# A change to a kernel

A Trainium2 kernel in raw Bass. Each change is traced through the code before it is run; then its result is given, and at the end why.

## The inputs

From the reference program:

~~~python
kernel_name = 'mk_dlrm_tower_d1_rec_r8_0af57e'
~~~

The reference program's inputs, by name, type and shape:

~~~text
r_bottom_mlp_out: float32 [2048, 128]
ids: int32 [2048, 27]
tbl_0: float32 [1000, 128]
tbl_1: float32 [12500, 128]
tbl_2: float32 [1250, 128]
tbl_3: float32 [125000, 128]
tbl_4: float32 [1000, 128]
tbl_5: float32 [12500, 128]
tbl_6: float32 [1250, 128]
tbl_7: float32 [1250, 128]
tbl_8: float32 [1000, 128]
tbl_9: float32 [12500, 128]
tbl_10: float32 [12500, 128]
tbl_11: float32 [12500, 128]
tbl_12: float32 [1000, 128]
tbl_13: float32 [1250, 128]
tbl_14: float32 [1000, 128]
tbl_15: float32 [1000, 128]
tbl_16: float32 [12500, 128]
tbl_17: float32 [12500, 128]
tbl_18: float32 [1250, 128]
tbl_19: float32 [12500, 128]
tbl_20: float32 [1250, 128]
tbl_21: float32 [1250, 128]
tbl_22: float32 [1250, 128]
tbl_23: float32 [1000, 128]
tbl_24: float32 [1250, 128]
tbl_25: float32 [1250, 128]
tbl_26: float32 [1000, 128]
W_top1: float32 [607, 512]
b_top1: float32 [512]
W_top2: float32 [512, 256]
b_top2: float32 [256]
W_top3: float32 [256, 1]
~~~

## The kernel

This version passes the check below.

~~~python
import concourse.bass as bass
from concourse import mybir
from contextlib import ExitStack
B = 2048
F = 27
D = 128
VOCAB = [1000, 12500, 1250, 125000, 1000, 12500, 1250, 1250, 1000, 12500, 12500, 12500, 1000, 1250,
         1000, 1000, 12500, 12500, 1250, 12500, 1250, 1250, 1250, 1000, 1250, 1250, 1000]
N1, N2 = 512, 256
PAIRS = F * (F - 1) // 2
ONE_HOT = 7
SMALL = min(VOCAB)
ONE_HOT_TABLES = [f for f in range(F) if VOCAB[f] == SMALL][-ONE_HOT:]
GATHERED_TABLES = [f for f in range(F) if f not in ONE_HOT_TABLES]
GATHERED = len(GATHERED_TABLES)
ORDER = GATHERED_TABLES + ONE_HOT_TABLES
TILE = 256
TILES = B // TILE
HALF = 128
CHUNKS = 8
ROWS = SMALL // CHUNKS
PARTS = 2
MASKS = 4
STAGES = 3
PAD = 32
GRAM_ROWS = 3 * PAD + F - 1
PACK = 4
SET = 32
SETS = HALF // SET
GROUP = 4
X_CHUNKS = 3
WEIGHT_LOADS = 6 + X_CHUNKS
def spread(count, most):
    n = -(-count // most)
    sizes = [count // n + (i < count % n) for i in range(n)]
    return [(sum(sizes[:i]), size) for i, size in enumerate(sizes)]
def fills_of_tile():
    gathers = [[("gather", h, f, n) for f, n in spread(GATHERED, GROUP)] for h in range(2)]
    lookups = [("mask", 0, f, n) for f, n in spread(ONE_HOT, 2)]
    if len(lookups) % 2:
        _, _, f, n = lookups.pop()
        lookups += [("mask", 0, f, 1), ("mask", 0, f + 1, 1)]
    return lookups, gathers[0], gathers[1]
LOOKUPS, HALF0, HALF1 = fills_of_tile()
G0, G1, FILLS = len(LOOKUPS), len(LOOKUPS) + len(HALF0), len(LOOKUPS) + 2 * len(HALF0)
assert FILLS % 2 == 0
PER_BANK = FILLS // 2
BLOCKS = [(F - X_CHUNKS - 3 * r, F - 1 - 3 * r) for r in range(-(-(F - 1) // X_CHUNKS))]
BLOCK_ROW = [sum(n for _, n in BLOCKS[:r]) for r in range(len(BLOCKS))]
X_ROWS = [sum(n for i, n in BLOCKS if i + c > 0) for c in range(X_CHUNKS)]
assert max(X_ROWS) <= 128
def build(nc, tables, idx_d, hot_ids_d, bottom_d, w1_d, wa_d, wb_d, b1_d, w2_d, b2_d, w3_d, ident_d, rowid_d, out_d):
    fp32, f32r, fp16, i32 = mybir.dt.float32, mybir.dt.float32r, mybir.dt.float16, mybir.dt.int32
    ALU = mybir.AluOpType
    ACT = mybir.ActivationFunctionType
    ctx = ExitStack()
    with ctx:
        def sb(name, shape, dt):
            return ctx.enter_context(nc.sbuf_tensor(name, shape, dt))
        def ps(name, shape):
            return ctx.enter_context(nc.psum_tensor(name, shape, fp32))
        def sem(name):
            return ctx.enter_context(nc.semaphore(name))
        idx = sb("idx", [128, 4, GATHERED], i32)
        rows = sb("rows", [128, 2, GATHERED * D], fp32)
        eT = sb("eT", [128, TILE, PAD], fp32)
        pairs = sb("pairs", [128, (F - 1) * TILE], fp32)
        stage = pairs[:, 0:STAGES * CHUNKS * D].rearrange("p (s n) -> p s n", s=STAGES)
        x = sb("x", [128, X_CHUNKS + 1, TILE], fp32)
        parts = sb("parts", [128, ONE_HOT, PARTS, CHUNKS * D], f32r)
        mask = sb("mask", [128, MASKS, CHUNKS, TILE], f32r)
        hot_i = sb("hot_i", [128, ONE_HOT, TILE], i32)
        hot_f = sb("hot_f", [128, ONE_HOT, TILE], fp16)
        rowid = sb("rowid", [128, CHUNKS], fp32)
        ident = sb("ident", [128, 128], fp32)
        w1 = sb("w1", [128, X_CHUNKS + 1, N1], fp32)
        wb = sb("wb", [128, N1], fp32)
        w2 = sb("w2", [128, N1 // 128, N2], fp32)
        w3 = sb("w3", [128, N2 // 128], fp32)
        b1 = sb("b1", [128, N1 // 128], fp32)
        b2 = sb("b2", [128, N2 // 128], fp32)
        h1 = sb("h1", [128, N1 // 128, TILE], fp32)
        h2 = sb("h2", [128, N2 // 128, TILE], fp32)
        y = sb("y", [1, TILE], fp32)
        col_bank = [ps(f"col_bank{b}", [128, 512]) for b in range(2)]
        gram_bank = [ps(f"gram_bank{b}", [128, SET // PACK, 128]) for b in range(2)]
        mlp_bank = [ps(f"mlp_bank{b}", [128, 2, TILE]) for b in range(2)]
        idx_loaded = [sem(f"idx_loaded{s}") for s in range(4)]
        gathered = [sem(f"gathered{h}") for h in range(2)]
        half_transposed = [sem(f"half_transposed{h}") for h in range(2)]
        rowid_loaded = sem("rowid_loaded")
        ident_loaded = sem("ident_loaded")
        weights_loaded = sem("weights_loaded")
        w1_summed = sem("w1_summed")
        pads_cleared = sem("pads_cleared")
        table_loaded = [sem(f"table_loaded{s}") for s in range(STAGES)]
        high_made = sem("high_made")
        low_made = sem("low_made")
        hot_ids_loaded = sem("hot_ids_loaded")
        hot_ids_cast = sem("hot_ids_cast")
        masks_made = sem("masks_made")
        looked_up = sem("looked_up")
        col_full = [sem(f"col_full{b}") for b in range(2)]
        col_copied = [sem(f"col_copied{b}") for b in range(2)]
        gram_full = [sem(f"gram_full{b}") for b in range(2)]
        gram_copied = [sem(f"gram_copied{b}") for b in range(2)]
        x_loaded = [sem(f"x_loaded{h}") for h in range(2)]
        bottom_loaded = sem("bottom_loaded")
        l1_full = sem("l1_full")
        h1_made = sem("h1_made")
        l2_full = sem("l2_full")
        h2_made = sem("h2_made")
        l3_full = sem("l3_full")
        y_made = sem("y_made")
        y_stored = sem("y_stored")
        def columns_of(group):
            kind, h, f, n = group
            if kind == "mask":
                return eT[:, :, GATHERED + f:GATHERED + f + n].rearrange("p s f -> p f s")
            return eT[:, h * HALF:(h + 1) * HALF, f:f + n].rearrange("p s f -> p f s")
        def filled(b, group):
            width = TILE if group[0] == "mask" else HALF
            return col_bank[b][:, 0:group[3] * width].rearrange("p (f s) -> p f s", f=group[3])
        def pairs_of(h, s, j):
            first = h * HALF + s * SET
            return pairs[0:F - 1, :].rearrange("p (g s) -> p s g", s=TILE)[:, first + j:first + SET:PACK, :]
        def gram_of(b, j):
            return gram_bank[b][PAD * j:PAD * j + F - 1, :, j * (F - 1):(j + 1) * (F - 1)]
        counted = [[g for g in range(G0, FILLS) if g not in (G1 - 1, FILLS - 1) and g % 2 == b] for b in range(2)]
        def fill_signal(t, g, group):
            kind, h, f, n = group
            if kind == "mask":
                return looked_up, t * ONE_HOT + (f + n)
            if g in (G1 - 1, FILLS - 1):
                return half_transposed[h], t + 2
            return col_full[g % 2], t * len(counted[g % 2]) + (counted[g % 2].index(g) + 1)
        block = ctx.enter_context(nc.Block())
        @block.gpsimd
        def _(pool):
            for h in range(2):
                pool.sem_inc(half_transposed[h], 1)
            with pool.Fori(0, TILES // 2) as u:
                for par in range(2):
                    for h in range(2):
                        pool.wait_ge(idx_loaded[2 * par + h], u * 16 + 16)
                        pool.wait_ge(half_transposed[h], u * 2 + (par + 1))
                        pool.nop(nofuse=True)
                        for n, f in enumerate(GATHERED_TABLES):
                            pool.indirect_dma_start(
                                out=rows[:, h, n * D:(n + 1) * D], out_offset=None, in_=tables[f],
                                in_offset=bass.IndirectOffsetOnAxis(ap=idx[:, 2 * par + h, n:n + 1], axis=0),
                            ).then_inc(gathered[h], 16)
        @block.sync
        def _(sp):
            def load_idx(t, slot):
                sp.dma_start(idx[:, slot, :], idx_d[bass.ds(t * 2 + slot % 2, 1)].rearrange("a p f -> (a p) f"))\
                    .then_inc(idx_loaded[slot], 16)
            def load_hot_ids(t):
                src = hot_ids_d[bass.ds(t, 1)].rearrange("a k s -> a (k s)").broadcast_to([128, ONE_HOT * TILE])
                sp.dma_start(hot_i[:, :, :].rearrange("p k s -> p (k s)"), src).then_inc(hot_ids_loaded, 16)
            def load_bottom(t):
                sp.dma_start(x[:, X_CHUNKS, :], bottom_d[:, bass.ds(t * TILE, TILE)]).then_inc(bottom_loaded, 16)
            def load_x(t, h):
                for b in range(2):
                    sp.wait_ge(gram_copied[b], t * SETS + (h + 1) * SETS // 2)
                for (i, n), row in zip(BLOCKS, BLOCK_ROW):
                    c = max(0, 1 - i)
                    src = pairs[0:n, (i + c - 1) * TILE:(i + X_CHUNKS - 1) * TILE].rearrange("p (c s) -> p c s", s=TILE)
                    sp.dma_start(x[row:row + n, c:X_CHUNKS, h * HALF:(h + 1) * HALF],
                                 src[:, :, h * HALF:(h + 1) * HALF]).then_inc(x_loaded[h], 16)
            def store_y(n, at, size):
                sp.wait_ge(y_made, n + 1)
                sp.dma_start(out_d[:, bass.ds(at, size)], y[0:1, 0:size]).then_inc(y_stored, 16)
            load_idx(0, 0)
            sp.dma_start(stage[0:ROWS, 0, :], tables[ONE_HOT_TABLES[0]].rearrange("(p c) d -> p (c d)", c=CHUNKS))\
                .then_inc(table_loaded[0], 16)
            load_hot_ids(0)
            sp.dma_start(rowid[:, :], rowid_d).then_inc(rowid_loaded, 16)
            for k, f in enumerate(ONE_HOT_TABLES):
                if k == STAGES:
                    sp.dma_start(ident[:, :], ident_d).then_inc(ident_loaded, 16)
                    for slot in range(1, 4):
                        load_idx(slot // 2, slot)
                if k >= STAGES:
                    sp.wait_ge(low_made, k - STAGES + 1)
                if k > 0:
                    sp.dma_start(stage[0:ROWS, k % STAGES, :], tables[f].rearrange("(p c) d -> p (c d)", c=CHUNKS))\
                        .then_inc(table_loaded[k % STAGES], 16)
            sp.dma_start(w1[:, X_CHUNKS, :], wa_d).then_inc(weights_loaded, 16)
            sp.dma_start(wb[:, :], wb_d).then_inc(weights_loaded, 16)
            for c in range(X_CHUNKS):
                sp.dma_start(w1[0:X_ROWS[c], c, :], w1_d[0:X_ROWS[c], c * N1:(c + 1) * N1]).then_inc(weights_loaded, 16)
            sp.dma_start(w2[:, :, :], w2_d.rearrange("(c p) n -> p c n", p=128)).then_inc(weights_loaded, 16)
            sp.dma_start(w3[:, :], w3_d).then_inc(weights_loaded, 16)
            sp.dma_start(b1[:, :], b1_d).then_inc(weights_loaded, 16)
            sp.dma_start(b2[:, :], b2_d).then_inc(weights_loaded, 16)
            sp.wait_ge(hot_ids_cast, 1)
            load_hot_ids(1)
            load_bottom(0)
            load_x(0, 0)
            load_x(0, 1)
            load_idx(2, 0)
            load_idx(2, 1)
            def tile(t, next_ids, next_slots):
                if next_ids:
                    sp.wait_ge(hot_ids_cast, t + 1)
                    load_hot_ids(t + 1)
                sp.wait_ge(l1_full, t * 2)
                load_bottom(t)
                load_x(t, 0)
                load_x(t, 1)
                store_y(t - 1, (t - 1) * TILE, TILE)
                for slot in next_slots:
                    load_idx(t + 2, slot)
            with sp.Fori(0, (TILES - 4) // 2) as u:
                tile(u * 2 + 1, True, (2, 3))
                tile(u * 2 + 2, True, (0, 1))
            tile(TILES - 3, True, (2, 3))
            tile(TILES - 2, True, ())
            tile(TILES - 1, False, ())
            store_y(TILES - 1, B - TILE, HALF)
            store_y(TILES, B - HALF, HALF)
            sp.wait_ge(y_stored, 16 * (TILES + 1))
        @block.scalar
        def _(act):
            def cast_ids(t):
                act.wait_ge(hot_ids_loaded, t * 16 + 16)
                act.wait_ge(masks_made, t * ONE_HOT)
                nc.scalar.activation(hot_f[:, :, :], hot_i[:, :, :], ACT.Copy).then_inc(hot_ids_cast, 1)
            def make_high(k):
                act.wait_ge(table_loaded[k % STAGES], 16 * (k // STAGES) + 16)
                nc.scalar.activation(parts[0:ROWS, k, 0, :], stage[0:ROWS, k % STAGES, :], ACT.Copy).then_inc(high_made, 1)
            def copy_columns(t, first, groups):
                for g, group in enumerate(groups, first):
                    if g % 2 == 1:
                        act.wait_ge(*fill_signal(t, g, group))
                        nc.scalar.activation(columns_of(group), filled(1, group), ACT.Copy).then_inc(col_copied[1], 1)
            def copy_pairs(t, h, later):
                if later:
                    act.wait_ge(x_loaded[h], t * (16 * len(BLOCKS)))
                else:
                    act.wait_ge(low_made, ONE_HOT)
                for s in range(1, SETS, 2):
                    act.wait_ge(gram_full[1], t * SETS + (h * SETS // 2 + s // 2 + 1))
                    for j in range(PACK):
                        last = nc.scalar.activation(pairs_of(h, s, j), gram_of(1, j), ACT.Copy)
                    last.then_inc(gram_copied[1], 1)
            def relu1(n, at, size):
                for b in range(2):
                    act.wait_ge(l1_full, n * 2 + (b + 1))
                    for m in range(2):
                        last = nc.scalar.activation(h1[:, 2 * b + m, at:at + size], mlp_bank[b][:, m, at:at + size],
                                                    ACT.Relu, bias=b1[:, 2 * b + m:2 * b + m + 1])
                    last.then_inc(h1_made, 1)
            def relu2(n, at, size):
                act.wait_ge(l2_full, n + 1)
                for m in range(2):
                    last = nc.scalar.activation(h2[:, m, at:at + size], mlp_bank[0][:, m, at:at + size], ACT.Relu,
                                                bias=b2[:, m:m + 1])
                last.then_inc(h2_made, 1)
            def copy_y(n, size, later):
                act.wait_ge(l3_full, n + 1)
                if later:
                    act.wait_ge(y_stored, n * 16)
                nc.scalar.activation(y[0:1, 0:size], mlp_bank[1][0:1, 0, 0:size], ACT.Copy).then_inc(y_made, 1)
            make_high(0)
            act.wait_ge(hot_ids_loaded, 16)
            nc.scalar.activation(hot_f[:, :, :], hot_i[:, :, :], ACT.Copy).then_inc(hot_ids_cast, 1)
            for k in range(1, ONE_HOT):
                make_high(k)
            copy_columns(0, 0, LOOKUPS)
            copy_columns(0, G0, HALF0)
            cast_ids(1)
            copy_pairs(0, 0, False)
            copy_columns(0, G1, HALF1)
            copy_pairs(0, 1, False)
            act.wait_ge(weights_loaded, 16 * WEIGHT_LOADS)
            def tile(t, y_later):
                copy_columns(t, 0, LOOKUPS)
                copy_columns(t, G0, HALF0)
                cast_ids(t + 1)
                relu1(t - 1, 0, TILE)
                copy_pairs(t, 0, True)
                copy_columns(t, G1, HALF1)
                relu2(t - 1, 0, TILE)
                copy_pairs(t, 1, True)
                copy_y(t - 1, TILE, y_later)
            tile(1, False)
            with act.Fori(2, TILES - 1) as t:
                tile(t, True)
            end = TILES - 1
            copy_columns(end, 0, LOOKUPS)
            copy_columns(end, G0, HALF0)
            relu1(end - 1, 0, TILE)
            copy_pairs(end, 0, True)
            copy_columns(end, G1, HALF1)
            relu2(end - 1, 0, TILE)
            copy_pairs(end, 1, True)
            copy_y(end - 1, TILE, True)
            relu1(end, 0, HALF)
            relu2(end, 0, HALF)
            copy_y(end, HALF, True)
            relu1(end + 1, HALF, HALF)
            relu2(end + 1, HALF, HALF)
            copy_y(end + 1, HALF, True)
        @block.vector
        def _(dve):
            nc.vector.memset(eT[:, :, F:PAD], 0.0).then_inc(pads_cleared, 1)
            def make_mask(t, k, chunks, later=True):
                if chunks[0] == 0:
                    dve.wait_ge(hot_ids_cast, t + 1)
                    if k >= MASKS:
                        dve.wait_ge(looked_up, t * ONE_HOT + (k - MASKS + 1))
                    elif later:
                        before = max(range(k, ONE_HOT, MASKS))
                        dve.wait_ge(looked_up, t * ONE_HOT - (ONE_HOT - before - 1))
                for c in chunks:
                    last = nc.vector.tensor_scalar(mask[0:ROWS, k % MASKS, c, :], hot_f[0:ROWS, k, :],
                                                   rowid[0:ROWS, c:c + 1], None, ALU.is_equal)
                if chunks[-1] == CHUNKS - 1:
                    last.then_inc(masks_made, 1)
            dve.wait_ge(rowid_loaded, 16)
            for k in range(ONE_HOT):
                table = stage[0:ROWS, k % STAGES, :]
                dve.wait_ge(high_made, k + 1)
                nc.vector.tensor_tensor(parts[0:ROWS, k, 1, :], table, parts[0:ROWS, k, 0, :].bitcast(fp32), ALU.subtract)\
                    .then_inc(low_made, 1)
                if k < MASKS:
                    make_mask(0, k, range(CHUNKS), False)
            def copy_columns(t, first, groups, masks_from=ONE_HOT):
                k = masks_from
                for g, group in enumerate(groups, first):
                    if g % 2 == 0:
                        while k < min(ONE_HOT, group[2] + MASKS):
                            make_mask(t, k, range(CHUNKS))
                            k += 1
                        dve.wait_ge(*fill_signal(t, g, group))
                        nc.vector.tensor_copy(columns_of(group), filled(0, group)).then_inc(col_copied[0], 1)
            def copy_pairs(t, h, later, with_masks):
                if later:
                    dve.wait_ge(x_loaded[h], t * (16 * len(BLOCKS)))
                for s in range(0, SETS, 2):
                    dve.wait_ge(gram_full[0], t * SETS + (h * SETS // 2 + s // 2 + 1))
                    for j in range(PACK):
                        last = nc.vector.tensor_copy(pairs_of(h, s, j), gram_of(0, j))
                    last.then_inc(gram_copied[0], 1)
                    if with_masks:
                        make_mask(t + 1, h, range(s * 2, s * 2 + 4))
            def tile(t, later, last):
                copy_columns(t, 0, LOOKUPS, 2 if later else MASKS)
                copy_columns(t, G0, HALF0)
                copy_pairs(t, 0, later, not last)
                copy_columns(t, G1, HALF1)
                copy_pairs(t, 1, later, not last)
            tile(0, False, False)
            dve.wait_ge(weights_loaded, 16 * WEIGHT_LOADS)
            nc.vector.tensor_tensor(w1[:, X_CHUNKS, :], w1[:, X_CHUNKS, :], wb[:, :], ALU.add).then_inc(w1_summed, 1)
            with dve.Fori(1, TILES - 1) as t:
                tile(t, True, False)
            tile(TILES - 1, True, True)
        @block.tensor
        def _(pe):
            def look_up(t, later):
                for g, (_, _, f, n) in enumerate(LOOKUPS):
                    b = g % 2
                    if later or g >= 2:
                        pe.wait_ge(col_copied[b], t * PER_BANK + g // 2)
                    for i in range(n):
                        k = f + i
                        if not later:
                            pe.wait_ge(low_made, k + 1)
                        pe.wait_ge(masks_made, t * ONE_HOT + (k + 1))
                        for c in range(CHUNKS):
                            for part in range(PARTS):
                                last = nc.tensor.matmul(
                                    col_bank[b][:, i * TILE:(i + 1) * TILE], parts[0:ROWS, k, part, c * D:(c + 1) * D],
                                    mask[0:ROWS, k % MASKS, c, :], start=(c == 0 and part == 0),
                                    stop=(c == CHUNKS - 1 and part == PARTS - 1))
                        last.then_inc(looked_up, 1)
            def transpose_rows(t, g, group, first):
                _, h, f, n = group
                if first:
                    pe.wait_ge(gathered[h], t * (16 * GATHERED) + 16 * GATHERED)
                pe.wait_ge(col_copied[g % 2], t * PER_BANK + g // 2)
                for i in range(n):
                    last = nc.tensor.transpose(col_bank[g % 2][:, i * HALF:(i + 1) * HALF],
                                               rows[:, h, (f + i) * D:(f + i + 1) * D], ident[:, :])
                last.then_inc(half_transposed[h] if f + n == GATHERED else col_full[g % 2], 1)
            def transposes(t, g, groups, between):
                for i, group in enumerate(groups):
                    transpose_rows(t, g + i, group, i == 0)
                    if i % 2 == 1 and between:
                        between.pop(0)()
                for step in between:
                    step()
            def multiply_pairs(t, h, later):
                fills = G1 if h == 0 else FILLS
                pe.wait_ge(col_copied[0], t * PER_BANK + (fills + 1) // 2)
                pe.wait_ge(col_copied[1], t * PER_BANK + fills // 2)
                for s in range(SETS):
                    n = h * SETS // 2 + s // 2
                    if later or n > 0:
                        pe.wait_ge(gram_copied[s % 2], t * SETS + n)
                    for q in range(SET // PACK):
                        a = h * HALF + s * SET + q * PACK
                        last = nc.tensor.matmul(
                            gram_bank[s % 2][0:GRAM_ROWS, q, 0:PACK * (F - 1)],
                            eT[:, a:a + PACK, :].rearrange("p s f -> p (s f)")[:, 0:GRAM_ROWS],
                            eT[:, a:a + PACK, 1:F], start=True, stop=True)
                    last.then_inc(gram_full[s % 2], 1)
            def layer1(n, blocks, at, size, later):
                for m in blocks:
                    if m == 2 and later:
                        pe.wait_ge(y_made, n)
                    for c in [X_CHUNKS, *range(X_CHUNKS)]:
                        k = X_ROWS[c] if c < X_CHUNKS else D
                        last = nc.tensor.matmul(mlp_bank[m // 2][:, m % 2, at:at + size], w1[0:k, c, m * 128:(m + 1) * 128],
                                                x[0:k, c, at:at + size], start=(c == X_CHUNKS), stop=(c == X_CHUNKS - 1))
                    if m % 2 == 1:
                        last.then_inc(l1_full, 1)
            def layer2(n, blocks, at, size):
                for m in blocks:
                    if m == 0:
                        pe.wait_ge(h1_made, n * 2 + 2)
                    for c in range(N1 // 128):
                        last = nc.tensor.matmul(mlp_bank[0][:, m, at:at + size], w2[:, c, m * 128:(m + 1) * 128],
                                                h1[:, c, at:at + size], start=(c == 0), stop=(c == N1 // 128 - 1))
                    if m == 1:
                        last.then_inc(l2_full, 1)
            def layer3(n, at, size):
                pe.wait_ge(h2_made, n + 1)
                for c in range(N2 // 128):
                    last = nc.tensor.matmul(mlp_bank[1][0:1, 0, 0:size], w3[:, c:c + 1], h2[:, c, at:at + size],
                                            start=(c == 0), stop=(c == N2 // 128 - 1))
                last.then_inc(l3_full, 1)
            def x_ready(t, halves):
                for h in halves:
                    pe.wait_ge(x_loaded[h], t * (16 * len(BLOCKS)) + 16 * len(BLOCKS))
                pe.wait_ge(bottom_loaded, t * 16 + 16)
            look_up(0, False)
            pe.wait_ge(ident_loaded, 16)
            transposes(0, G0, HALF0, [])
            pe.wait_ge(pads_cleared, 1)
            multiply_pairs(0, 0, False)
            transposes(0, G1, HALF1, [])
            multiply_pairs(0, 1, False)
            pe.wait_ge(weights_loaded, 16 * WEIGHT_LOADS)
            pe.wait_ge(w1_summed, 1)
            def tile(t, l1_later):
                look_up(t, True)
                x_ready(t - 1, range(2))
                transposes(t, G0, HALF0, [lambda m=m: layer1(t - 1, [m], 0, TILE, l1_later) for m in range(4)])
                multiply_pairs(t, 0, True)
                transposes(t, G1, HALF1, [lambda m=m: layer2(t - 1, [m], 0, TILE) for m in range(2)])
                multiply_pairs(t, 1, True)
                layer3(t - 1, 0, TILE)
            tile(1, False)
            with pe.Fori(2, TILES - 1) as t:
                tile(t, True)
            end = TILES - 1
            look_up(end, True)
            x_ready(end - 1, range(2))
            transposes(end, G0, HALF0, [lambda m=m: layer1(end - 1, [m], 0, TILE, True) for m in range(4)])
            multiply_pairs(end, 0, True)
            transposes(end, G1, HALF1, [lambda m=m: layer2(end - 1, [m], 0, TILE) for m in range(2)])
            multiply_pairs(end, 1, True)
            layer3(end - 1, 0, TILE)
            x_ready(end, [0])
            layer1(end, range(4), 0, HALF, True)
            layer2(end, range(2), 0, HALF)
            layer3(end, 0, HALF)
            x_ready(end, [1])
            layer1(end + 1, range(4), HALF, HALF, True)
            layer2(end + 1, range(2), HALF, HALF)
            layer3(end + 1, HALF, HALF)
def kernel(**inputs):
    import numpy as np
    import concourse.bacc as bacc
    from concourse.bass_utils import run_bass_kernel_spmd
    nc = bacc.Bacc("TRN2", target_bir_lowering=False, num_devices=1)
    arrays = {}
    def put(name, a):
        a = np.ascontiguousarray(a)
        arrays[name] = a
        return nc.dram_tensor(name, a.shape, mybir.dt.from_np(a.dtype), kind="ExternalInput").ap()
    ids = np.asarray(inputs["ids"])
    w_top1 = np.asarray(inputs["W_top1"])
    w1_pairs = np.zeros((max(X_ROWS), X_CHUNKS, N1), w_top1.dtype)
    for (first, n), row in zip(BLOCKS, BLOCK_ROW):
        for i in range(max(first, 1), first + X_CHUNKS):
            for j in range(i):
                a, b = max(ORDER[i], ORDER[j]), min(ORDER[i], ORDER[j])
                w1_pairs[row + j, i - first] = w_top1[D + a * (a - 1) // 2 + b]
    tables = [put(f"in_tbl_{f}", inputs[f"tbl_{f}"]) for f in range(F)]
    args = [
        put("in_gather_ids", ids[:, GATHERED_TABLES].reshape(B // HALF, HALF, GATHERED)),
        put("in_hot_ids", ids[:, ONE_HOT_TABLES].reshape(TILES, TILE, ONE_HOT).transpose(0, 2, 1)),
        put("in_bottom", np.asarray(inputs["r_bottom_mlp_out"]).T),
        put("in_w1_pairs", w1_pairs.reshape(-1, X_CHUNKS * N1)),
        put("in_w1_bottom_a", w_top1[0:D]),
        put("in_w1_bottom_b", w_top1[D + PAIRS:]),
        put("in_b1", np.asarray(inputs["b_top1"]).reshape(N1 // 128, 128).T),
        put("in_w2", inputs["W_top2"]),
        put("in_b2", np.asarray(inputs["b_top2"]).reshape(N2 // 128, 128).T),
        put("in_w3", np.asarray(inputs["W_top3"]).reshape(N2 // 128, 128).T),
        put("in_identity", np.eye(128, dtype=np.float32)),
        put("in_row_of_chunk", np.arange(128 * CHUNKS, dtype=np.float32).reshape(128, CHUNKS)),
    ]
    out = nc.dram_tensor("out_y", (1, B), mybir.dt.float32, kind="ExternalOutput").ap()
    build(nc, tables, *args, out)
    r = run_bass_kernel_spmd(nc, [arrays], core_ids=[0])
    return r.results[0]["out_y"].reshape(B, 1)
~~~

## The check

Each version is built for the chip and then run in the instruction-level simulator with its race detector on. The run must end, and the outputs must be finite and agree with the reference within bounds. A version can fail by a data race, a semaphore race, a deadlock, NaN or inf, wrong values, a read of memory that it has not written, or a refusal by the build. The simulator fills memory that was never written with NaN and refuses most reads of bytes that still belong to an earlier tile.

## Change 1, to the kernel above

~~~diff
--- before.py
+++ after.py
@@ -8,7 +8,7 @@
          1000, 1000, 12500, 12500, 1250, 12500, 1250, 1250, 1250, 1000, 1250, 1250, 1000]
 N1, N2 = 512, 256
 PAIRS = F * (F - 1) // 2
-ONE_HOT = 7
+ONE_HOT = 8
 SMALL = min(VOCAB)
 ONE_HOT_TABLES = [f for f in range(F) if VOCAB[f] == SMALL][-ONE_HOT:]
 GATHERED_TABLES = [f for f in range(F) if f not in ONE_HOT_TABLES]
@@ -20,7 +20,7 @@
 CHUNKS = 8
 ROWS = SMALL // CHUNKS
 PARTS = 2
-MASKS = 4
+MASKS = 3
 STAGES = 3
 PAD = 32
 GRAM_ROWS = 3 * PAD + F - 1
~~~

### Trace

1. Hunk 1: `ONE_HOT` 7 to 8. It touches `ONE_HOT_TABLES`, `GATHERED`, `LOOKUPS`, the shapes of `idx`, `rows`, `parts`, `hot_i`, `hot_f`, and the counts on `looked_up`, `masks_made`, `low_made`, `high_made`, `gathered`.
   Hunk 2: `MASKS` 4 to 3. It touches the shape of `mask`, the slot `k % MASKS`, the waits in `make_mask`, and the bound `group[2] + MASKS` in the vector `copy_columns`.

2. Tables. Is there an eighth table of 1000 rows? `VOCAB` has 1000 at 0, 4, 8, 12, 14, 15, 23, 26, which is eight. `ORDER` is rebuilt from the same lists and the host packs `w1_pairs` through it. `GATHERED` becomes 19. This closes.

3. Fills. `spread(8, 2)` gives (0,2), (2,2), (4,2), (6,2), four lookup groups, so no split is made. `spread(19, 4)` gives sizes 4, 4, 4, 4, 3. Then G0 = 4, G1 = 9, FILLS = 14, even, PER_BANK 7. These are the former numbers, and `f + n == GATHERED` still holds only for the last group of a half (16 + 3 = 19). A lookup group fills 2 × 256 columns, one bank.

4. Space, bytes per partition. `idx` 304, `rows` 19456, `eT` 32768, `pairs` 26624, `x` 4096: 83248. `parts` 8·2·1024·4 = 65536, `mask` 3·8·256·4 = 24576: 173360. `hot_i` 8192, `hot_f` 4096, `rowid` 32, `ident` 512: 186192. `w1` 8192, `wb` 2048, `w2` 4096, small ones 32: 200560. `h1` 4096, `h2` 2048, `y` 1024: 207728. The Trainium skill's SBUF page leaves about 208 KiB after the descriptor scratch. It fits with about 5,100 spare.

5. Table staging. Does the eighth table overwrite a live stage? Table 7 uses slot 1 after `sp.wait_ge(low_made, k - STAGES + 1)` = 5, which is the subtraction of k = 4, the slot's last reader. The scalar read of k = 4 is covered, since `low_made` of k = 4 follows `high_made` 5. `make_high(7)` waits for 48 on `table_loaded[1]`, its third load. Closed.

6. Mask reuse. Slots now hold {0,3,6}, {1,4,7}, {2,5}. For k ≥ 3 the wait is `t * ONE_HOT + (k - MASKS + 1)`, so mask 3 waits for lookup 0 and mask 6 for lookup 3. Across tiles `before` is 6, 7, 5 for k = 0, 1, 2, giving 8t − 1, 8t, 8t − 2, each the count after the slot's last lookup of the tile before. No overwrite there.

7. Are all eight masks made? In the start loop `if k < MASKS` makes masks 0, 1, 2, so `masks_made` = 3. Tile 0 calls `copy_columns(t, 0, LOOKUPS, 2 if later else MASKS)` with k = 3. The vector engine takes even g only.
   At g = 0, `group[2]` = 0: `while k < min(ONE_HOT, group[2] + MASKS)` is k < 3, nothing made. It waits for `looked_up` 2, which masks 0 and 1 allow, and copies.
   At g = 2, `group[2]` = 4: the bound is min(8, 7) = 7. Masks 3, 4, 5, 6 are made, waiting for `looked_up` 1, 2, 3, 4, all reachable. `masks_made` = 7.
   g = 3 is odd and belongs to the scalar engine, so the loop never reaches k = 7. With the old constants the bound was min(7, 8) = 7, the full set.

8. Could mask 7 come from elsewhere? The next call, `copy_columns(t, G0, HALF0)`, has `masks_from=ONE_HOT` = 8 and makes none. `copy_pairs` makes only `make_mask(t + 1, h, ...)` with h = 0 or 1, for the next tile. No line makes mask 7.

9. Tensor engine in tile 0. Groups 0 to 2 run: k = 5 needs `masks_made` 6, and the bank waits are `col_copied[0]` 1 for g = 2 and `col_copied[1]` 1 for g = 3, both met after fills 0 and 1 are copied. In g = 3, k = 6 needs 7 and runs, so `looked_up` = 7. Then k = 7 executes `pe.wait_ge(masks_made, t * ONE_HOT + (k + 1))` = 8, while the count is 7.

10. Can a later mask of tile 1 supply the eighth increment? The vector engine copies g = 2 after `looked_up` 6, then takes g = 4 of HALF0 and waits for `col_full[0]` ≥ 1. That increment comes from `transpose_rows`, which the tensor queue holds behind `look_up(0, False)`. The first `copy_pairs` lies further on. So the count stays at 7.

11. The other engines. Scalar waits at g = 3 for `looked_up` 8, now 7. Sync goes on to `sp.wait_ge(hot_ids_cast, 1)`, satisfied, then `load_hot_ids(1)`, `load_bottom(0)` and `load_x(0, 0)`, whose wait on `gram_copied[0]` is never met. Pool waits in its next round for `half_transposed`. Nothing can free the tensor queue.

12. Ranking. The missing mask 7 blocks tile 0 on every schedule, before any output is stored. Space, table staging and slot reuse close. No unordered access or never-written read was found ahead of it. The forecast is a hang: tensor waits for an eighth `masks_made`, and vector waits for a `col_full[0]` that stands behind it.

Verdict before the run: it deadlocks (chance of passing: 2 in 100).

### Result

The version deadlocked.

~~~text
DeadlockException: Deadlock detected!
simulate(): machine quiescent with 47 timeline(s) still parked — deadlock:
  core 0 I-1381: parked on SemWait { wait: SyncWait { sync_type: semaphore, id: 120, ant_name: Some("masks_made"), wait_mode: sem_ge_imm, wait_value: Some(8), wait_reg: None }, receive_overhead_ns: 29 }
  core 0 I-191: parked on SemWai
~~~

## Trying a fix

Steps 7 to 10 found it: the message's `masks_made` wait with `wait_value` 8 is the tensor wait for mask 7, which the bound `group[2] + MASKS` never reaches. The repair must raise that bound by one; `MASKS = 4` would undo hunk 2.

~~~diff
--- before.py
+++ after.py
@@ -332,5 +332,5 @@
                 for g, group in enumerate(groups, first):
                     if g % 2 == 0:
-                        while k < min(ONE_HOT, group[2] + MASKS):
+                        while k < min(ONE_HOT, group[2] + MASKS + 1):
                             make_mask(t, k, range(CHUNKS))
                             k += 1
~~~

Group 0 now makes masks through 3 and group 2 through 7. Mask 3 waits for lookup 0 and mask 7 for lookup 4, both within the fill about to be copied, whose masks are already made and whose bank is free, so no new cycle arises. Later tiles start at mask 2 and behave alike. Space is unchanged. The remaining risk is a fault in later tiles that the hang hid, since none of them has run. Chance of passing: 93 in 100.

The patched version passed the check.

The run confirms the bound as the fault; the patched version was not run on a chip. The patch cures it and keeps both constants, though neither hunk was tested alone. In tile 0 and in later tiles the group 0 copy now comes after mask 3, which the unpatched bound left to group 2. "The repair must raise that bound by one" is too strong: `group[2] + group[3] + MASKS` would also reach mask 7, as would a mask loop after the lookup copies.

## Why change 1 failed

A wait for a count needs a producer that reaches that count on every path. Here the rule comes from the code: each mask that the tensor engine consumes must be made by the vector engine. It makes the first masks of a tile ahead of the lookup copies (0 to 2 in the start loop for tile 0, 0 and 1 in `copy_pairs` for later tiles) and leaves the rest to the loop in `copy_columns`, which runs before even-numbered groups alone. The old constants gave min(7, 4 + 4) = 7, the full set; the new ones gave min(8, 4 + 3) = 7, one short of eight. A chip would hang too (not run): the Trainium skill's page on debugging hangs lists unsatisfiable semaphore waits as a cause.

The trace in hindsight. The forecast of the trace was right. Step 7 decided it, by running the even groups by hand and comparing the bound with eight masks. Step 8 excluded every other producer, and steps 9 and 10 reached the exact wait that the message prints and showed that no later mask could arrive. The pass of the patched version, which keeps both constants, supports the closings on space, table staging and slot reuse in the simulator; it settles nothing about a chip.

To carry over. When a ring is made shallower or its item count is raised, run the producer's loop bound to its last trip and compare the number made with the consumer's highest wait, especially where the producer visits only every second group.
